# A change to a kernel

A Trainium2 kernel in Tile. Each change is traced through the code before it is run; then its result is given, and at the end why.

## The reference

~~~python
import numpy as np
import jax
import jax.numpy as jnp
def _softmax(x, axis=-1):
    return jax.nn.softmax(x, axis=axis)
def _gelu(x):
    return jax.nn.gelu(x, approximate=True)
def _silu(x):
    return jax.nn.silu(x)
def _sigmoid(x):
    return jax.nn.sigmoid(x)
def _layernorm(x, axis=-1, eps=1e-05):
    m = jnp.mean(x, axis=axis, keepdims=True)
    v = jnp.var(x, axis=axis, keepdims=True)
    return (x - m) / jnp.sqrt(v + eps)
def _scatter_add(tgt, idx, src, axis=0):
    return tgt.at[idx].add(src)
def _segment_sum(src, seg, n):
    return jax.ops.segment_sum(src, seg, n)
kernel_name = 'mk_gnn_resnorm_d1_gnn_r8_b32963'
def setup_inputs(seed: int=0):
    np.random.seed(seed)
    _w = jnp.asarray
    def _rec_inputs():
        import jax
        import jax.numpy as jnp
        _gk = jax.random.key(seed)
        x = -0.000202 + 1 * jax.random.normal(jax.random.fold_in(_gk, 1), (6250, 128), jnp.float32)
        src = jax.random.randint(jax.random.fold_in(_gk, 2), (100000,), 0, 6250, jnp.int32)
        dst = jax.random.randint(jax.random.fold_in(_gk, 3), (100000,), 0, 6250, jnp.int32)
        _o = jnp.argsort(dst, stable=True)
        src = src[_o]
        dst = dst[_o]
        edge_attr_4 = 0.000714719 + 1.00021 * jax.random.normal(jax.random.fold_in(_gk, 11), (100000, 4), jnp.float32)
        return (x, src, dst, edge_attr_4)
    x, src, dst, edge_attr_4 = _rec_inputs()
    def _L0_gnn_setup():
        import jax, jax.numpy as jnp
        import numpy as np
        N = 6250
        E = 100000
        H = 128
        ED = 4
        def layer_norm(x, g, b, eps=1e-05):
            mu = jnp.mean(x, axis=-1, keepdims=True)
            var = jnp.mean(jnp.square(x - mu), axis=-1, keepdims=True)
            return (x - mu) * jax.lax.rsqrt(var + eps) * g + b
        key = jax.random.key(seed)
        ks = jax.random.split(key, 12)
        def lin(k, fan_in, fan_out):
            bound = 1.0 / np.sqrt(fan_in)
            kw, kb = jax.random.split(k)
            W = jax.random.uniform(kw, (fan_in, fan_out), minval=-bound, maxval=bound, dtype=jnp.float32)
            b = jax.random.uniform(kb, (fan_out,), minval=-bound, maxval=bound, dtype=jnp.float32)
            return (W, b)
        node_features = jax.random.normal(ks[0], (N, H), dtype=jnp.float32)
        edge_index = jax.random.randint(ks[1], (2, E), 0, N, dtype=jnp.int32)
        edge_features = jax.random.normal(ks[2], (E, ED), dtype=jnp.float32)
        mW1, mb1 = lin(ks[3], 2 * H + ED, H)
        mW2, mb2 = lin(ks[4], H, H)
        uW1, ub1 = lin(ks[5], 2 * H, H)
        uW2, ub2 = lin(ks[6], H, H)
        ln_g = jnp.ones((H,), dtype=jnp.float32)
        ln_b = jnp.zeros((H,), dtype=jnp.float32)
        return {'node_features': node_features, 'edge_features': edge_features, 'mW1': mW1, 'mb1': mb1, 'mW2': mW2, 'mb2': mb2, 'uW1': uW1, 'ub1': ub1, 'uW2': uW2, 'ub2': ub2, 'ln_g': ln_g, 'ln_b': ln_b, 'edge_index': edge_index}
    _L0_gnn_all = _L0_gnn_setup()
    _L0_gnn_in = {k: v for k, v in _L0_gnn_all.items() if k in ('mW1', 'mb1', 'mW2', 'mb2', 'uW1', 'ub1', 'uW2', 'ub2', 'ln_g', 'ln_b')}
    del _L0_gnn_all
    return {'x': x, 'src': src, 'dst': dst, 'edge_attr_4': edge_attr_4, 'L0_gnn_mW1': _L0_gnn_in['mW1'], 'L0_gnn_mb1': _L0_gnn_in['mb1'], 'L0_gnn_mW2': _L0_gnn_in['mW2'], 'L0_gnn_mb2': _L0_gnn_in['mb2'], 'L0_gnn_uW1': _L0_gnn_in['uW1'], 'L0_gnn_ub1': _L0_gnn_in['ub1'], 'L0_gnn_uW2': _L0_gnn_in['uW2'], 'L0_gnn_ub2': _L0_gnn_in['ub2'], 'L0_gnn_ln_g': _L0_gnn_in['ln_g'], 'L0_gnn_ln_b': _L0_gnn_in['ln_b']}
def reference(x, src, dst, edge_attr_4, L0_gnn_mW1, L0_gnn_mb1, L0_gnn_mW2, L0_gnn_mb2, L0_gnn_uW1, L0_gnn_ub1, L0_gnn_uW2, L0_gnn_ub2, L0_gnn_ln_g, L0_gnn_ln_b):
    import jax
    import jax.numpy as jnp
    def _L0_gnn_ref(node_features, edge_features, mW1, mb1, mW2, mb2, uW1, ub1, uW2, ub2, ln_g, ln_b, edge_index):
        import jax, jax.numpy as jnp
        import numpy as np
        N = 6250
        E = 100000
        H = 128
        ED = 4
        def layer_norm(x, g, b, eps=1e-05):
            mu = jnp.mean(x, axis=-1, keepdims=True)
            var = jnp.mean(jnp.square(x - mu), axis=-1, keepdims=True)
            return (x - mu) * jax.lax.rsqrt(var + eps) * g + b
        src = edge_index[0]
        dst = edge_index[1]
        msg_in = jnp.concatenate([node_features[src], node_features[dst], edge_features], axis=1)
        h = jax.nn.silu(msg_in @ mW1 + mb1)
        messages = h @ mW2 + mb2
        aggregated = jax.ops.segment_sum(messages, dst, num_segments=N)
        upd_in = jnp.concatenate([node_features, aggregated], axis=1)
        u = jax.nn.silu(upd_in @ uW1 + ub1)
        updated = u @ uW2 + ub2
        return layer_norm(node_features + updated, ln_g, ln_b)
    edge_index = jnp.stack([src, dst])
    x = _layernorm(x + _L0_gnn_ref(x, edge_attr_4, L0_gnn_mW1, L0_gnn_mb1, L0_gnn_mW2, L0_gnn_mb2, L0_gnn_uW1, L0_gnn_ub1, L0_gnn_uW2, L0_gnn_ub2, L0_gnn_ln_g, L0_gnn_ln_b, edge_index), axis=-1)
    return x
~~~

## The kernel

This version passes the check below. Parts that the changes do not touch are left out, as marked.

~~~python
from contextlib import ExitStack
from bisect import bisect_right
from math import ceil, floor, prod, sqrt
import concourse.bass as bass
import concourse.tile as tile
from concourse import mybir
from concourse.masks import make_identity
from concourse._compat import with_exitstack
F32 = mybir.dt.float32
I32 = mybir.dt.int32
F16 = mybir.dt.float16
BF16 = mybir.dt.bfloat16
# ... lines 13 to 18 left out
P = 128
EPS = 1e-5
IN_RANGE = "indices of nodes, which the reference takes to be in range"
# ... lines 22 to 40 left out
):
    nc = tc.nc
    N, H = x.shape
    E, ED = edge_attr.shape
    assert H == P and mW1.shape[0] == 2 * H + ED
    NT = -(-N // P)
    NP = NT * P
    G = 8
    GE = G * P
    NG = -(-E // GE)
    assert NG <= P
    W = 80
# ... lines 53 to 57 left out
    KA = 9 * ED
    K1 = KB + KA
    RB = 2
    AHEAD = 4
    LEAD = 3
    PACE = 3.5
    NEAR = 2.5
    RAW = 5
    NM = 4
    NST = 3
    NC = 10
    EC = E // NC
    EQ = 80
    EJ = EC // EQ
    TI = -(-E // P)
    SQ = 112
    SK = NG * G // SQ
    assert NG % RB == 0 and EC * NC == E and EJ * EQ == EC and SQ * SK == NG * G
    BN = 4
    batches = [(BN * k, BN) for k in range(NT // BN - 1)]
    rest_t = NT - BN * len(batches)
    batches += [(NT - rest_t, rest_t - 2), (NT - 2, 2)]
# ... lines 80 to 86 stand in the diff
    GR = 4
    C = GE // GR
    GT = C // P
    R = QN * GR
    RS = -(-R // 32) * 32
    SORTED = 8
    S0 = 96
# ... lines 94 to 104 stand in the diff
    assert RS <= P and W <= S0 and S0 + G * ED == P and listed[RAW] == RAW
    def turn_of(g):
        return listed.index(g)
    def stage_of(g):
        return next((j for j, l in enumerate(listed) if l >= g), len(listed))
    def pair_stage(k):
# ... lines 111 to 116 stand in the diff
    def end_of(k):
        return min(sum(n for _, n in batches[: k + 1]) * P, N)
    assert all(end_of(made_for(g)) >= min(N, g * GE * N // E + W + 60) for g in range(NG))
    def ahead(g, n):
        i = listed.index(g) + n
        return listed[i] if i < len(listed) else NG
    def window(b, quarter):
        def edge(node, sign):
            q = node * GE / N
            return q + sign * (sqrt(16 * max(q - q * q / GE, 0.0) + SLACK) + 1.5)
        lo = max(floor(edge(b * P, -1)), quarter * QB)
        hi = min(ceil(edge(min(b * P + P - 1, N - 1), 1)) + 1, quarter * QB + QB)
        return lo, hi
    consts = ctx.enter_context(tc.tile_pool(name="consts", bufs=1))
    dram = ctx.enter_context(tc.tile_pool(name="dram", bufs=1, space=DRAM))
    def groups(n, g):
        return [(i, min(g, n - i)) for i in range(0, n, g)]
    def tiles_of(g):
        return min(G, TI - g * G)
    def batch_of(g):
        return next(k for k in range(NB) if g <= last[k])
    def bcast(name, row):
        t = consts.tile([P, H], F32, name=name)
# ... lines 140 to 142 left out
    def counted(ins, to, share=1.0):
        work_at.append(work_at[-1] + share * max(P, prod(to.shape[1:])))
        product_at.append(ins)
    def matmul(to, *operands, share=1.0, **flags):
        counted(nc.tensor.matmul(to, *operands, **flags), to, share)
    def transpose(to, *operands):
        counted(nc.tensor.transpose(to, *operands), to)
    edges = ExitStack()
    edges.enter_context(tc.manual_schedule())
    kept = edges.enter_context(tc.tile_pool(name="kept", bufs=1))
    gath = edges.enter_context(tc.tile_pool(name="gath", bufs=AHEAD + 2))
    work = edges.enter_context(tc.tile_pool(name="edge", bufs=2))
    node = edges.enter_context(tc.tile_pool(name="node", bufs=2))
    ps = edges.enter_context(tc.tile_pool(name="edge_ps", bufs=2, space=PSUM))
    ps1 = edges.enter_context(tc.tile_pool(name="one_ps", bufs=1, space=PSUM))
    start = ExitStack()
    first = start.enter_context(tc.tile_pool(name="first", bufs=1, side="right"))
    GH = G // 2
    def half_bank():
        return ps.tile([P, GH, P], F32, name="pre", bufs=3)
# ... lines 163 to 166 left out
    def bank():
        return ps1.tile([P, BN, P], F32, name="pn", bufs=2)
# ... lines 169 to 172 left out
    w1 = consts.tile([P, 2, H], F32, name="w1")
# ... lines 174 to 184 left out
    def load_first(k):
# ... lines 186 to 188 left out
        else:
            load_x(eng, k, first, name="xf", bufs=NX)
# ... lines 191 to 196 left out
    ident = consts.tile([P, P], F32, name="ident")
# ... lines 198 to 202 left out
    src_i = consts.tile([P, NG, G], I32, name="src_i")
# ... lines 204 to 211 left out
    sd = dram.tile([4, QN * GE], F16, name="sd")
    xt_d = dram.tile([NB, P, BN * P], F32, name="xt_d")
    near_d = dram.tile([NG, GE], F16, name="near_d")
    ea_d = dram.tile([3 * ED, NG * GE], BF16, name="ea_d")
# ... lines 216 to 246 left out
    dst_l = first.tile([P, GE], I32, name="dst_l")
    full, rest = divmod(E, GE)
    low = full // 32 * 32
    if rest:
        nc.vector.memset(dst_l[low:NG], N)
    nc.sync.dma_start(dst_l[:low], dst[: low * GE].rearrange("(p j) -> p j", j=GE))
    for k in range(low, full):
        nc.sync.dma_start(
            dst_l[k : k + 1], dst[k * GE : (k + 1) * GE].rearrange("(o j) -> o j", o=1)
        )
    if rest:
        nc.sync.dma_start(
            dst_l[full : full + 1, :rest], dst[full * GE :].rearrange("(o j) -> o j", o=1)
        )
    dst_t, dst_l = dst_l, dst_l[:NG]
    w_row = ps1.tile([P, W], F32, name="w_row")
    A = kept.tile([P, NT, H], F32, name="A")
    nc.vector.tensor_copy(w_row, w_row_i)
    p_rows = consts.tile([P, G], F32, name="p_rows")
    nc.vector.tensor_copy(p_rows, p_row_i)
    p_col = p_rows[:, 0:1]
    p_less = consts.tile([P, G], F32, name="p_less")
    nc.vector.tensor_scalar(p_less, p_row_i, -1.0, None, op0=OP.mult)
    part_i = first.tile([P, 1], I32, name="part_i")
# ... lines 271 to 277 stand in the diff
    zero = consts.tile([P, 1], F32, name="zero")
    nc.vector.memset(zero, 0.0)
    third_i = first.tile([P, 1], I32, name="third_i")
    nc.vector.tensor_scalar(third_i, p_row_i[:, 0:1], 43.0, None, op0=OP.mult)
    nc.vector.tensor_scalar(third_i, third_i, 7, None, op0=OP.logical_shift_right)
    third = consts.tile([P, 1], F32, name="third")
    nc.vector.tensor_copy(third, third_i)
    rel = consts.tile([P, NG, G], F32, name="rel")
    base_p = consts.tile([P, NG], F32, name="base_p")
    base_i = consts.tile([1, NG], I32, name="base_i")
    quarter_i = consts.tile([1, NG, GR], I32, name="quarter_i")
    off_i = consts.tile([1, NG], I32, name="off_i")
    bad_i = consts.tile([1, 1], I32, name="bad_i")
    rel_s = consts.tile([P, QN, G], F32, name="rel_s")
    apart = first.tile([R, 1], F32, name="apart")
    def to_row(col, n):
        pt = narrow()
        transpose(pt[0:1, :n], col, ident[:n, :n])
        return pt[0:1, :n]
    parts = {}
    def halves():
        return bank().rearrange("p i f -> p (i f)"), selected()
    def lists_1():
        base_c = first.tile([NG, 1], F32, name="base_c")
        nc.vector.tensor_copy(base_c, dst_l[:, 0:1])
        rel_t = first.tile([P, GE], F32, name="rel_n")
        rel_n = rel_t[:NG]
        nc.vector.tensor_scalar(rel_n, dst_l, base_c, None, op0=OP.subtract)
        rel_h = first.tile([P, GE], F16, name="rel_h")
# ... lines 307 to 309 left out
        nc.vector.tensor_tensor(
            by_quarter(rel_h[:NG]), by_quarter(rel_n),
            by_quarter(rel_n)[:, :, 0:1].to_broadcast([NG, GR, QB]), op=OP.subtract,
# ... lines 313 to 325 left out
                    sum(n for _, n in batches[: k + 1]) * P - W,
                )
    def lists_2():
        n = G // 2
        to = rel.rearrange("c g i -> c i g")
        for h, pt in enumerate(halves()):
            for i in range(n):
                at = (h * n + i) * P
                transpose(
                    pt[:, i * NG : (i + 1) * NG], parts["rel_n"][:, at : at + P], ident[:NG, :NG]
                )
            nc.vector.tensor_copy(
                to[:, h * n : h * n + n, :], pt[:, : n * NG].rearrange("c (i g) -> c i g", g=NG)
            )
        base_f = first.tile([1, NG], F32, name="base_f")
        nc.vector.tensor_copy(base_f, to_row(parts["base_c"], NG))
        quarter_f = first.tile([1, NG, GR], F32, name="quarter_f")
        pt = narrow()
        for u in range(GR):
            transpose(pt[0:1, u * NG : u * NG + NG], parts["begin"][:, u : u + 1], ident[:NG, :NG])
        nc.vector.tensor_copy(quarter_f, pt[0:1, : GR * NG].rearrange("o (r g) -> o g r", r=GR))
        parts.update(base_f=base_f, quarter_f=quarter_f)
# ... lines 348 to 354 stand in the diff
        nc.vector.tensor_sub(off, base_f, off)
        nc.vector.tensor_scalar(off_i, off, 0.0, float(AW - W), op0=OP.max, op1=OP.min)
        lim = first.tile([1, NG], F32, name="lim")
        nc.vector.tensor_copy(lim, ceil_i[:, G // 2 : G // 2 + NG])
        nc.vector.tensor_tensor(base_i, base_f, lim, op=OP.min)
        top = first.tile([1, NG], F32, name="top")
        nc.vector.tensor_scalar(top, lim, float(W - WQ), None, op0=OP.add)
        top_q = top[:, :, None].to_broadcast([1, NG, GR])
        quarter_f = parts["quarter_f"]
        low_f = first.tile([1, NG, GR], F32, name="low_f")
        nc.vector.tensor_tensor(low_f, quarter_f, top_q, op=OP.min)
        nc.vector.tensor_scalar(quarter_i, low_f, 3.0, None, op0=OP.mult)
        nc.vector.tensor_sub(quarter_f, quarter_f, low_f)
        parts.update(off=off, lim=lim)
    def rest_of_sources():
        src_n = parts["src_n"] = first.tile([SQ, SK, P], F32, name="src_n")
        nc.vector.tensor_copy(src_n[:, : SK - 1], src_l[:, 1:])
        k0 = 1
        for n, pt in zip((4, SK - 5), halves()):
            for k in range(n):
                transpose(pt[:, k * SQ : (k + 1) * SQ], src_n[:, k0 - 1 + k, :], ident[:SQ, :SQ])
            nc.vector.tensor_copy(src_s[:, k0 * SQ : (k0 + n) * SQ], pt[:, : n * SQ])
# ... lines 377 to 393 left out
    def check_3():
        off, lim = parts["off"], parts["lim"]
        worst = parts["worst"] = first.tile([1, 6], F32, name="worst")
        nc.vector.tensor_reduce(
            worst[:, 5:6], parts["quarter_f"].rearrange("o g r -> o (g r)"), AX.X, OP.max
        )
        nc.vector.tensor_reduce(worst[:, 1:2], off, AX.X, OP.min)
        nc.vector.tensor_scalar(worst[:, 1:2], worst[:, 1:2], -1.0, None, op0=OP.mult)
        nc.vector.tensor_reduce(worst[:, 2:3], off, AX.X, OP.max)
        nc.vector.tensor_scalar(worst[:, 2:3], worst[:, 2:3], float(W - AW), None, op0=OP.add)
        nc.vector.tensor_sub(lim, parts["base_f"], lim)
        nc.vector.tensor_reduce(worst[:, 3:4], lim, AX.X, OP.max)
    def check_4():
        worst = parts["worst"]
        nc.vector.tensor_reduce(worst[:, 4:5], to_row(apart, R), AX.X, OP.max)
        nc.vector.tensor_scalar(worst[:, 4:5], worst[:, 4:5], -SLACK, None, op0=OP.add)
        nc.vector.tensor_reduce(worst[:, 0:1], to_row(parts["far"][:, 0:1], NG), AX.X, OP.max)
        nc.vector.tensor_reduce(worst[:, 0:1], worst, AX.X, OP.max)
        nc.vector.tensor_scalar(bad_i, worst[:, 0:1], 0.0, None, op0=OP.is_gt)
    turn = edges.enter_context(tc.tile_pool(name="turn", bufs=1))
    ea_l = {}
    def attributes(c):
        t = turn.tile([EQ, EJ * ED], F32, name="ea_l")
        chunk = edge_attr[c * EC : (c + 1) * EC]
# ... lines 418 to 436 stand in the diff
    def by_node(t):
        return t[:NP].rearrange("(i p) f -> p i f", p=P)
    def turned_x(k, pt, pool, **kw):
        n = batches[k][1]
        for i in range(n):
            transpose(pt[:, i, :], xs[k][:, i, :], ident)
        xT[k] = pool.tile([P, BN * P], F32, **kw)
        nc.scalar.copy(xT[k][:, : n * P], pt[:, :n, :].rearrange("p i f -> p (i f)"))
    def product(k, part, pm):
        n = batches[k][1]
        for i in range(n):
            matmul(
                pm[:, i, :], xT[k][:, i * P : (i + 1) * P], w1[:, part, :], start=True, stop=True
            )
    b_f, b_p = {}, {}
    def make_b(k):
        i0, n = batches[k]
        pm = bank()
        product(k, 1, pm)
        tb = b_f[k] = turn.tile([P, BN, H], F32, name="tb")
        b_p[k] = turn.tile([P, BN, 3, H], BF16, name="tp")
        nc.vector.tensor_add(tb[:, :n], pm[:, :n], b1[:, None, :].to_broadcast([P, n, H]))
        nc.sync.dma_start(by_node(tab_b)[:, i0 : i0 + n, :], tb[:, :n])
    def part_b(k, step):
        i0, n = batches[k]
        f, p = b_f[k][:, :n], b_p[k][:, :n]
        if step in (0, 2):
            nc.scalar.copy(p[:, :, step // 2], f)
        if step == 1:
            nc.vector.tensor_sub(f, f, p[:, :, 0])
        if step == 3:
            nc.vector.tensor_sub(p[:, :, 2], f, p[:, :, 1])
            to = tab_p[: 3 * NP].rearrange("(i p s) f -> p i s f", p=P, s=3)
            nc.sync.dma_start(
                to[:, i0 : i0 + n].rearrange("p i s f -> p i (s f)"),
# ... lines 472 to 479 left out
    def turned_first(k):
# ... lines 481 to 483 left out
        else:
            turned_x(k, pt, first, name="xT", bufs=2)
# ... lines 486 to 505 left out
    for k in range(NM):
        mv.append(consts.tile([P, GR, H], BF16, name=f"mv{k}"))
    wa_f = first.tile([ED, H], F32, name="wa_f")
    wa_p = first.tile([ED, 3, 3, H], BF16, name="wa_p")
    def fill_weights(step):
        if step == 0:
            nc.sync.dma_start(wa_f, mW1[2 * H :])
            return
        for k in range(3):
            nc.vector.tensor_copy(wa_p[:, k], wa_f[:, None, :].to_broadcast([ED, 3, H]))
            if k < 2:
                nc.vector.tensor_sub(wa_f, wa_f, wa_p[:, k, 0])
        nc.sync.dma_start(
            w_d.rearrange("(a d) f -> d a f", d=ED), wa_p.rearrange("d j i f -> d (j i) f")
# ... lines 520 to 523 left out
    def fill_ends():
# ... lines 525 to 530 left out
        nc.sync.dma_start(ea_d[:, E:], none[: 3 * ED, : NG * GE - E])
    w2 = consts.tile([P, H], F32, name="w2")
    u1 = consts.tile([P, 2, H], F32, name="u1")
    u2 = consts.tile([P, H], F32, name="u2")
    mb2_row = consts.tile([1, H], F32, name="mb2_row")
    mb2_col = consts.tile([P, 1], F32, name="mb2_col")
    ub1_col = consts.tile([P, 1], F32, name="ub1_col")
    wc = consts.tile([P, H], F32, name="wc")
    bc_row = consts.tile([1, H], F32, name="bc_row")
    ub2_rows = consts.tile([P, H], BF16, name="ub2_rows")
    ones_16 = consts.tile([P, P], BF16, name="ones_16")
# ... lines 542 to 557 left out
    def merged():
# ... lines 559 to 561 left out
        nc.scalar.copy(w2t, pt[:, :H])
        pw = narrow()
        matmul(pw[:, :H], w2t, u1[:, 1, :], start=True, stop=True)
        nc.scalar.copy(wc, pw[:, :H])
        pb = narrow()
        matmul(pb[0:1, :H], mb2_col, u1[:, 1, :], start=True, stop=True)
        nc.scalar.copy(bc_row, pb[0:1, :H])
        rows = late.pop("rows")
        part = first.tile([96, H], BF16, name="ub2_part")
        nc.scalar.copy(ub2_rows[0:1], rows[0:1])
        nc.scalar.copy(part, rows)
        nc.vector.tensor_sub(rows, rows, part)
        nc.scalar.copy(ub2_rows[32:33], rows[32:33])
        nc.scalar.copy(part, rows)
# ... lines 576 to 579 left out
    for k in range(NST):
        stbuf.append(consts.tile([P, GE], BF16, name=f"st{k}"))
# ... lines 582 to 590 left out
    def numbers(of, eng, top):
        return nc.values_load_multi_w_load_instructions(
            of,
# ... lines 594 to 603 left out
    def load(g):
# ... lines 605 to 609 left out
        for u, at in enumerate(numbers(quarter_i[0:1, g], ENG.SP, 3 * NP)):
            nc.sync.dma_start(mv[turn_of(g) % NM][:KB, u], tab_p[bass.ds(at, KB), :])
        for k in range(KB, K1, 3 * ED):
            nc.sync.dma_start(
                stbuf[turn_of(g) % NST][k : k + 3 * ED], ea_d[:, g * GE : (g + 1) * GE]
            )
    oh, pre, xg, h_s = {}, {}, {}, {}
    def matrices(g):
# ... lines 618 to 620 left out
        nc.vector.tensor_scalar(
            stbuf[turn_of(g) % NST][:KB], near.pop(g), third[:KB], None, op0=OP.is_equal
# ... lines 623 to 630 left out
    def turned_rows(g):
        ga = rows.pop(g)
        xg[g] = first.tile([P, G, P], F32, name="xg", bufs=2)
        for h in range(2):
# ... lines 635 to 637 left out
            nc.scalar.copy(xg[g][:, cut_of(h, G)], px)
    def before_rows(g):
# ... lines 640 to 644 left out
        for i in range(tiles_of(g)):
            if i % GH == 0:
                pre[g].append(half_bank())
            to = pre[g][-1][:, i % GH, :]
            matmul(
                to, st[:, i, :], mv[turn_of(g) % NM][:, i // GT], start=True, stop=not raw, share=1 / 4
            )
            if raw:
                matmul(to, xg[g][:, i, :], w1[:, 0, :], start=False, stop=True)
        xg.pop(g, None)
    def hidden(g):
# ... lines 656 to 659 left out
        p = pre.pop(g)
        s = rows.pop(g) if g >= RAW else None
        for k, half in enumerate(p):
            i = cut_of(k, n)
            of = half[:, : i.stop - i.start]
            if s is not None:
                nc.vector.tensor_add(s[:, i], s[:, i], of)
                of = s[:, i]
            nc.scalar.activation(h[:, i], of, AF.Silu)
    def counted_of(t):
        return t[:, P : P + 2 * W].rearrange("p (a w) -> p a w", a=2)
    def counts(o, n, to):
        ones_of = o.rearrange("p i w -> p (i w)").bitcast(BF16)
        ones_of = ones_of.rearrange("p (i w s) -> p i w s", i=G, s=2)[:, :, :W, 1]
        for i in range(0, n, 2):
            matmul(
                to, ones_16, ones_of[:, i : i + 2], start=i == 0, stop=i + 2 >= n, share=1 / 4
            )
    def sums(g):
        n = tiles_of(g)
        h, o = h_s.pop(g) if g in h_s else hbuf[turn_of(g) % 2], oh.pop(g)
# ... lines 681 to 694 left out
    def open_batch(k):
# ... lines 696 to 698 left out
        if k:
            width = batches[k - 1][1] * P
            c0 = AW - width
            nc.scalar.copy(acc[k][:, :c0], acc[k - 1][:, width:])
            nc.scalar.copy(deg[k][:, :c0], deg[k - 1][:, width:])
        nc.scalar.copy(acc[k][:, c0:], zero.to_broadcast([P, AW - c0]))
        nc.scalar.copy(deg[k][:, c0:], zero[0:1].to_broadcast([1, AW - c0]))
    def count(g, pt):
        to = deg[batch_of(g)][:, bass.ds(offs[g], W)]
        for a in range(2):
            nc.vector.tensor_add(to, to, counted_of(pt)[0:1, a])
    def add(g, pt):
        k = batch_of(g)
        to = acc[k][:, bass.ds(offs[g], W)]
        nc.vector.tensor_add(to, to, pt[:, :W])
# ... lines 714 to 717 left out
    var = consts.tile([P, 2 * BN, 2], F32, name="var")
    nc.vector.memset(var, 1.0)
    pu, uT, y_sb, z_sb = {}, {}, {}, {}
    def moments(to, v, n):
        for i in range(n):
            st = node.tile([P, 6], F32, name="bn")
            nc.vector.bn_stats(st, v[:, i, :])
            nc.vector.bn_aggr(to[:, i, :], st)
    def node_x(k):
        n = batches[k][1]
        pu[k] = (bank().rearrange("p i f -> p (i f)") if k < NB - 1 else selected())[:, : n * P]
        matmul(pu[k], u1[:, 0, :], xT.pop(k)[:, : n * P], start=True, stop=False)
    def node_u(k):
# ... lines 731 to 733 left out
        p = pu.pop(k)
# ... lines 735 to 737 left out
        uT[k] = node.tile([P, BN, P], F32, name="uT", bufs=1)
        nc.scalar.activation(uT[k][:, :n].rearrange("p i f -> p (i f)"), p, AF.Silu, bias=ub1_col)
    def node_y(k):
        n = batches[k][1]
        u = uT.pop(k)
        py = bank()
# ... lines 744 to 749 left out
        y_sb[k] = node.tile([P, BN, H], F32, name="y", bufs=1)
# ... lines 751 to 760 left out
    def inverse(lo, hi, k=None):
        r = node.tile([P, 2, 2 * BN], F32, name="r")
        nc.scalar.activation(r[:, 0, lo:hi], var[:, lo:hi, 1], AF.Sqrt, bias=eps)
# ... lines 764 to 775 left out
    def scaled(to, v, r, lo, n):
        for i in range(n):
            nc.scalar.activation(
                to[:, i, :],
                v[:, i, :],
                AF.Identity,
                bias=r[:, 1, lo + i : lo + i + 1],
                scale=r[:, 0, lo + i : lo + i + 1],
            )
    def node_z(k, r):
        n = batches[k][1]
        y, z = y_sb.pop(k), z_sb[k]
# ... lines 788 to 792 left out
    def node_o(k, r):
        i0, n = batches[k]
        o = node.tile([P, BN, H], F32, name="o")
        scaled(o, z_sb.pop(k), r, BN, n)
# ... lines 797 to 802 left out
    def node_stage(j):
        for k in range(NB - 2):
            u = stage_of(last[k] + 1)
# ... lines 806 to 814 left out
        for k in range(2, NB):
            w = batches[k][1] * P
            if j == b_stage(k) - 1:
                xT[k] = node.tile([P, BN * P], F32, name="xB", bufs=1)
# ... lines 819 to 821 left out
            for step in (1, 3):
                if j == b_stage(k) + (step + 1) // 2:
                    part_b(k, step)
            if j == (stage_of(last[k] + 1) if k < NB - 2 else turn_of(last[k])) - 2:
# ... lines 826 to 828 left out
    def turned_lists():
        pt = selected()
        for f, of in enumerate((src_i, rel)):
            picked = first.tile([P, QN, G], F32, name="picked")
            nc.vector.tensor_copy(
                picked.rearrange("c (a u) i -> c a (u i)", u=2),
                of[:, Q0 : Q0 + QN // 2 * QD, :].rearrange("c (a u) i -> c a (u i)", u=QD)[
# ... lines 836 to 838 left out
            for u in range(GT):
                at = f * C + u * P
                transpose(
                    pt[:R, at : at + P],
# ... lines 843 to 846 left out
    def sort_steps():
        LR = GR.bit_length() - 1
        LC = C.bit_length() - 1
# ... lines 850 to 856 left out
        def cut(t, d, u, turn=False):
            v = t.rearrange("p (a x b) -> p a x b", x=2, b=1 << d)[:, :, u]
            return v[:, :, ::-1] if turn else v
        def make():
            pt = turned_lists()
            nc.vector.tensor_scalar(
                pos_i, pos_i, GE * P - 1, None, op0=OP.bitwise_and
# ... lines 864 to 874 left out
            nc.vector.tensor_scalar(src_q, pt[:R, :C], float(GE), None, op0=OP.add)
# ... lines 876 to 884 left out
        at = [0]
        def stage(d, turn, last):
            of = keys[:, at[0]]
            at[0] = 1 - at[0]
            to = natural if last else keys[:, at[0]]
            for u, op in ((0, OP.min), (1, OP.max)):
                nc.vector.tensor_tensor(cut(to, d, u), cut(of, d, 0), cut(of, d, 1, turn), op=op)
        def signed(s):
            nc.vector.tensor_scalar(natural, natural, sign[:, s : s + 1], None, op0=OP.mult)
        def across(x, turn):
            other = rel_q
            nc.vector.stream_shuffle(whole_q, whole, [p ^ x for p in range(32)])
            nc.vector.scalar_tensor_tensor(
                natural, other[:, ::-1] if turn else other, -1.0, natural, op0=OP.mult, op1=OP.max
            )
        def plain():
            nc.vector.tensor_scalar(keys[:, at[0]], natural, sign[:, 0:1], None, op0=OP.mult)
        todo = [make]
        for level in range(1, 11):
            if level > LC:
# ... lines 905 to 908 left out
                for x, turn, k in plan:
                    todo.append(lambda c=k if s is None else LR + k: signed(c))
                    s = k
                    todo.append(lambda x=x, turn=turn: across(x, turn))
                todo.append(plain)
            top = min(level, LC) - 1
            for d in range(top, -1, -1):
                turn = level <= LC and d == top and d > 0
                last = level >= LC and d == 0
                todo.append(lambda d=d, turn=turn, last=last: stage(d, turn, last))
        def spread():
            k = natural.bitcast(I32)
            U = dst_t[:R, : 4 * C].rearrange("r (f c) -> r f c", f=4)
            for f, (by, mask) in enumerate(((18, GE - 1), (10, P - 1), (7, G - 1), (0, P - 1))):
# ... lines 923 to 925 left out
            V = parts["rel_t"][:R].bitcast(F16)[:, : 4 * C].rearrange("r (f c) -> r f c", f=4)
# ... lines 927 to 937 left out
        def distance():
            nc.vector.tensor_scalar(
                node_i, natural.bitcast(I32), 18, None, op0=OP.logical_shift_right
            )
            q = keys[:, 0]
            nc.vector.tensor_scalar(
                q, node_i, -float(GE), GE / N, op0=OP.add, op1=OP.mult
            )
            d = natural
            nc.vector.scalar_tensor_tensor(
                d, pos_i, -1.0 / P, q, op0=OP.mult, op1=OP.add
            )
            nc.vector.tensor_mul(d, d, d)
            s = rel_i.bitcast(F32)
            nc.vector.tensor_scalar(s, q, 16.0 / GE, -16.0, op0=OP.mult, op1=OP.add)
            nc.vector.tensor_mul(s, s, q)
            nc.vector.tensor_add(d, d, s)
            nc.vector.tensor_reduce(apart, d, AX.X, OP.max)
        return todo + [check_1, check_2, spread, distance, check_3, check_4], turned_back
    sel = []
    def prepare():
        pool = edges.enter_context(tc.tile_pool(name="sel", bufs=1, side="right"))
# ... lines 960 to 966 stand in the diff
        }
        t["st"] = [pool.tile([P, HB], F32, name=f"st_s{k}") for k in range(2)]
        t["mv"] = [pool.tile([P, H], F32, name=f"mv_s{k}") for k in range(2)]
        t["at"] = [pool.tile([P, P], F32, name=f"at_s{k}") for k in range(2)]
        for m in t["st"]:
            nc.vector.memset(m[S0 - 32 : S0], 0.0)
        for m in t["mv"]:
            nc.vector.memset(m[S0 - 32 : S0], 0.0)
        for m in t["at"]:
            nc.vector.memset(m[:, :S0], 0.0)
        t["low"] = pool.tile([P, NT, H], BF16, name="A_low")
        t["first"] = pool.tile([P, AC + 1, 2, H], BF16, name="A_high")
        for i in range(G):
            for m in t["mv"]:
                nc.sync.dma_start(m[S0 + ED * i : S0 + ED * i + ED], mW1[2 * H :])
        sel.append(t)
    now = {}
    A_16 = A.rearrange("p i f -> p (i f)").bitcast(BF16).rearrange("p (i s f) -> p i s f", s=2, f=H)
    def parts_of(b):
        t = sel[0]
        upper = t["first"][:, b] if b < AC + 1 else A_16[:, b - AC - 1]
# ... lines 988 to 993 left out
    def split_high(c):
        a, upper, _ = piece(c)
        nc.scalar.copy(upper[:, :, 0], a)
    def split_middle(c):
        a, upper, _ = piece(c)
        nc.vector.tensor_sub(a, a, upper[:, :, 0])
        nc.scalar.copy(upper[:, :, 1], a)
# ... lines 1001 to 1003 left out
    def load_part(k, u):
        t = sel[0]
        q = by_sort[k]
        of = sd[:, q * GE : (q + 2) * GE].rearrange("f (g r c) -> f g r c", g=2, r=GR)[:, :, u, :]
        sc = now["sc", u] = t["sc"]()
        ar = now["ar", u] = t["ar"]()
        for f in range(2):
            nc.sync.dma_start(
                sc[:, f], of[f].rearrange("(o g) c -> o g c", o=1).to_broadcast([P, 2, QB])
            )
        nc.sync.dma_start(
            ar[:W], of[3].rearrange("(o g) c -> o g c", o=1).to_broadcast([W, 2, QB])
        )
        nc.sync.dma_start(
            ar[S0:], of[2].rearrange("(o g) c -> o g c", o=1).to_broadcast([P - S0, 2, QB])
        )
    def load_attributes(k):
        for v in range(2):
            nc.sync.dma_start(
                sel[0]["at"][v][:, S0:],
                edge_attr[(k + v) * GE : (k + v + 1) * GE].rearrange("(c a) d -> c (a d)", a=G),
            )
    def load_rows(k):
        for v, at in enumerate(numbers(base_i[0:1, k : k + 2], ENG.SP, NP)):
            need_offs(k + v)
            nc.sync.dma_start(sel[0]["mv"][v][:W], tab_b[bass.ds(at, W), :])
    def sorted_matrices(k, u):
        t = sel[0]
        nc.vector.tensor_scalar(
            t["st"][u % 2][:W], now["ar", u][:W].rearrange("p g c -> p (g c)"), p_col[:W], None,
            op0=OP.is_equal,
        )
        Oc = now["Oc", u] = t["Oc"]()
        nc.vector.tensor_scalar(
            Oc, now["sc", u][:, 1].rearrange("p g c -> p (g c)"), p_col, None, op0=OP.is_equal
        )
    def picks(u):
        key = now.pop(("sc", u))[:, 0].rearrange("p g c -> p (g c)")
        for part_r in range(2):
            O = sel[0]["O"]()
            for j in range(G // 2):
                r = part_r * (G // 2) + j
                if j < 2:
                    nc.vector.tensor_scalar(
                        O[:, j], key, p_rows[:, r : r + 1], None, op0=OP.is_equal
# ... lines 1049 to 1055 stand in the diff
    def attribute_part(u):
        t = sel[0]
        px = now["px", u] = bank().rearrange("p i f -> p (i f)")
        Oc = now.pop(("Oc", u))
        for v in range(2):
            cols = slice(v * QB, (v + 1) * QB)
            matmul(px[:, cols], t["at"][v], Oc[:, cols], start=True, stop=True)
    def attribute_rest(u):
        t = sel[0]
        px = now.pop(("px", u))
        nc.vector.scalar_tensor_tensor(
            t["st"][u % 2][S0:], now.pop(("ar", u))[S0:].rearrange("p g c -> p (g c)"),
            part[S0:], px[S0:], op0=OP.is_equal, op1=OP.mult,
        )
    def selections(u):
        t = sel[0]
        po = now["po", u] = selected()
        todo = []
        for v in range(2):
            cols = slice(v * QB, (v + 1) * QB)
            todo.append((po[:, cols], t["mv"][v], t["st"][u % 2][:, cols], 1.0))
        to = po.rearrange("p (g c) -> p g c", g=2)
        for part_r in range(2):
            O = now.pop(("O", u, part_r)).rearrange("p r (g c) -> p r g c", g=2)
            r0 = part_r * (G // 2)
            for b in range(NT):
                if r0 <= b % G < r0 + G // 2:
                    lo, hi = window(b, u)
                    if lo < hi:
                        cols = slice(lo - u * QB, hi - u * QB)
                        for a in parts_of(b):
                            todo.append((to[:, :, cols], a, O[:, b % G - r0, :, cols], 1 / 3))
        return todo
    def select(part_of):
        lo, hi = sum(shares[:part_of]), sum(shares[: part_of + 1])
        for u in range(GR):
            x, y = max(lo, u), min(hi, u + 1)
            if y - x > 1e-6:
# ... lines 1094 to 1097 left out
                for i in range(round((x - u) * n), round((y - u) * n)):
                    to, a, of, share = todo[i]
                    matmul(to, a, of, start=i == 0, stop=i == n - 1, share=share)
                if y > u + 1 - 1e-6:
                    sorted_hidden(u)
    def sorted_hidden(u):
        now["hT", u] = sel[0]["hT"]()
        nc.scalar.activation(now["hT", u], now.pop(("po", u)), AF.Silu)
    def turned_hidden(k, u):
# ... lines 1107 to 1111 left out
        hT = now.pop(("hT", u))
        for i in range(BN):
            transpose(px[:, i, :], hT[:, i * P : (i + 1) * P], ident)
        nc.scalar.copy(
# ... lines 1116 to 1134 left out
    def parts_ahead(j):
        for k in range(2, NB):
            for step in (0, 2):
                if j == b_stage(k) + 1 + step // 2:
                    part_b(k, step)
    def sorted_ahead(j):
        for k, u in units_at(j, load_at):
            load_part(k, u)
        for k in pair_at(j, ROWS):
            load_rows(k)
    def sorted_early(j):
        for k, u in units_at(j, match_at):
            sorted_matrices(k, u)
        for k, u in units_at(j, turn_at):
            turned_hidden(k, u)
        for _, u in units_at(j, part_at):
            attribute_part(u)
        slot(j, 0)
    def sorted_middle(j):
        for _, u in units_at(j, part_at):
            attribute_rest(u)
        for _, u in units_at(j, pick_at):
# ... lines 1157 to 1162 left out
    def sorted_late(j):
# ... lines 1164 to 1166 left out
        for k in pair_at(j, ATTR):
            load_attributes(k)
    def tables():
        steps = []
        def b_first(k):
            make_b(k)
            destinations(k)
        stages = [lists_1, lists_2, lists_3, rest_of_sources]
        def parts_first(*steps):
            for k, step in steps:
                part_b(k, step)
        stages += [lambda: b_first(0), lambda: parts_first((0, 0), (0, 1))]
        beside = [
            lambda: parts_first((0, 2), (0, 3)),
            lambda: b_first(1),
            lambda: parts_first((1, 0), (1, 1)),
            lambda: parts_first((1, 2), (1, 3)),
        ]
        turned_first(0)
        for k in range(NB):
            if k + 1 < NB:
                turned_first(k + 1)
                if 2 + NX <= k + 1 + NX < NB:
                    load_first(k + 1 + NX)
            make_a(k)
            for step in fills[2 * k : 2 * k + 2]:
                step()
# ... lines 1194 to 1200 stand in the diff
                if not steps:
                    steps, turned_back = sort_steps()
                beside.pop(0)()
                for step in steps[:3]:
                    step()
                steps = steps[3:]
        return steps, turned_back
    todo, turned_back = tables()
    tables_end = work_at[-1]
    open_batch(0)
    for g in range(2):
        load(g)
        matrices(g)
    load(2)
    for g in range(2):
        turned_rows(g)
    before_rows(0)
    hidden(0)
    for j, g in enumerate(listed):
        begun[g] = work_at[-1]
        if g == 2:
            weights()
        if g == 5:
            merged()
        if g == SORTED:
            turned_back()
            start.close()
            prepare()
        pieces = [g - SORTED] if 0 <= g - SORTED < 4 else []
# ... lines 1230 to 1240 stand in the diff
            fetch(ahead(g, AHEAD))
        if g + 2 < RAW:
            turned_rows(g + 2)
        load(ahead(g, LEAD))
        matrices(ahead(g, 2))
        for c in pieces:
            split_middle(c)
        if g < SORTED:
            n = -(-len(todo) // (SORTED - g))
            for step in todo[:n]:
                step()
            todo = todo[n:]
        if g == last[NB - 2] + 1:
            node_y(NB - 2)
        before_rows(ahead(g, 1))
        sorted_early(j)
        if g == last[NB - 2] + 1:
            r = inverse(0, 2 * BN, NB - 2)
            node_z(NB - 2, r)
            node_o(NB - 3, r)
        hidden(ahead(g, 1))
        if g == NG - 1:
            with_b(NB - 1)
            node_x(NB - 1)
        sorted_middle(j)
        for c in pieces:
            split_low(c)
        made = all_sums(j, g)
        slot(j, 1)
# ... lines 1270 to 1275 stand in the diff
    k = NB - 1
    n = batches[k][1]
    node_u(k)
    junk = node.tile([P, 1], F32, name="junk", bufs=1)
    nc.scalar.activation(junk, eps, AF.Sqrt)
    node_y(k)
    r = inverse(0, BN + batches[k - 1][1], k)
    node_z(k, r)
    node_o(k - 1, r)
    node_o(k, inverse(BN, BN + n))
    knots = [g for g in listed if g <= Q0 + 1 or g - 1 in by_sort or g > max(by_sort)]
    turns = [turn_of(g) for g in knots]
    for ins, g, i in paced:
        t = turn_of(g) + i / G
        t -= (PACE if g < NG - 2 else PACE - 1) + NEAR * max(0.0, 1 - (t - RAW - 1) / (2 * RAW))
        if g < RAW:
            until = tables_end * (G * g + i - 2) / (RAW * G - 2)
        else:
            k = bisect_right(turns, t) - 1
            share = (t - turns[k]) / (turns[k + 1] - turns[k])
            until = begun[knots[k]] + share * (begun[knots[k + 1]] - begun[knots[k]])
# ... lines 1297 to 1304 left out
    def update(pool, acc, deg, x_sb, xT):
        with ExitStack() as nodes:
            keep = nodes.enter_context(tc.tile_pool(name=f"keep{pool}", bufs=1))
            work = nodes.enter_context(tc.tile_pool(name=f"node{pool}", bufs=2))
            ps = nodes.enter_context(tc.tile_pool(name=f"node_ps{pool}", bufs=2, space=PSUM))
# ... lines 1310 to 1316 left out
            for i0, n in groups(NT, BG):
# ... lines 1318 to 1329 left out
                nc.scalar.activation(
                    uT[:, :n].rearrange("p i f -> p (i f)"), ps_u[:, : n * P], AF.Silu, bias=ub1_col
# ... lines 1332 to 1342 left out
            def inv_std(m, n):
                r = work.tile([P, 2, n], F32, name="r")
                nc.scalar.activation(r[:, 0, :], m[:, :, 1], AF.Sqrt, bias=eps)
# ... lines 1346 to 1360 left out
            for i0, n in groups(NT, BO):
# ... lines 1362 to 1367 left out
                for i in range(n):
                    nc.scalar.activation(
# ... lines 1370 to 1372 left out
                        bias=r[:, 1, i : i + 1],
                        scale=r[:, 0, i : i + 1],
# ... lines 1375 to 1382 left out
                for i in range(n):
                    nc.scalar.activation(
# ... lines 1385 to 1387 left out
                        bias=rz[:, 1, i : i + 1],
                        scale=rz[:, 0, i : i + 1],
                    )
                store(o, i0, n)
    bad = nc.values_load(bad_i[0:1, 0:1], min_val=0, max_val=1,
                         skip_runtime_bounds_check_because="the result of a comparison")
    with tc.If(bad > 0):
        with tc.tile_pool(name="all", bufs=1) as whole:
# ... lines 1396 to 1402 left out
            general(
                tc, tab_a, tab_b, src_i, rel, base_p, ea_d, p_col, ident, mW1, acc_all, deg_all
            )
            xT_all = whole.tile([P, NP], F32, name="xT_all")
            with tc.tile_pool(name="turned", bufs=2, space=PSUM) as turned:
# ... lines 1408 to 1412 left out
def general(tc, tab_a, tab_b, src_i, rel, base_p, ea_d, p_col, ident, mW1, acc, deg):
    nc = tc.nc
    NP, H = tab_a.shape
    _, NG, G = src_i.shape
    ED = ea_d.shape[0] // 3
    GE = G * P
# ... lines 1419 to 1421 left out
    with ExitStack() as es:
        dram = es.enter_context(tc.tile_pool(name="g_dram", bufs=1, space=DRAM))
        keep = es.enter_context(tc.tile_pool(name="g_keep", bufs=1))
        ps = es.enter_context(tc.tile_pool(name="g_ps", bufs=1, space=PSUM))
# ... lines 1426 to 1436 left out
        we = keep.tile([ED, H], F32, name="we")
# ... lines 1438 to 1447 left out
        with tc.For_i(0, NG, 1) as g:
# ... lines 1449 to 1454 left out
            ea_g = keep.tile([ED, GE], F32, name="ea_g")
            ea_p = keep.tile([ED, 3, GE], BF16, name="ea_p")
            nc.sync.dma_start(
                ea_p, ea_d[:, bass.ds(g * GE, GE)].rearrange("(s d) e -> d s e", d=ED)
            )
            nc.vector.tensor_tensor(ea_g, ea_p[:, 0], ea_p[:, 1], op=OP.add)
            nc.vector.tensor_tensor(ea_g, ea_g, ea_p[:, 2], op=OP.add)
# ... lines 1462 to 1486 left out
                before = keep.tile([P, P], F32, name="before")
# ... lines 1488 to 1544 left out
~~~

## The check

Each version is built for the chip and then run in the instruction-level simulator with its race detector on. The run must end, and the outputs must be finite and agree with the reference within bounds. A version can fail by a data race, a semaphore race, a deadlock, NaN or inf, wrong values, a read of memory that it has not written, or a refusal by the build. The simulator fills memory that was never written with NaN and refuses most reads of bytes that still belong to an earlier tile. Tile gives a tile its slot at its first write; tiles of one tag take their slots in the order in which the code first writes them, while other ready work may be reordered; a deadlock over slots is found when the kernel is built.

## Change 1, to the kernel above

~~~diff
--- before.py
+++ after.py
@@ -80,7 +80,7 @@
     NB = len(batches)
     last = [G * k + G for k in range(NB - 2)] + [NG - 4, NG - 1]
     assert rest_t == 5 and last[NB - 3] == NG - 10
-    Q0, QD, QN = 18, 8, 20
+    Q0, QD, QN = 18, 7, 22
     firsts = [Q0 + QD * q for q in range(QN // 2)]
     by_sort = {k + u: 2 * q + u for q, k in enumerate(firsts) for u in range(2)}
     listed = [g for g in range(NG) if g not in by_sort]
@@ -94,11 +94,11 @@
     HB = GE // 2
     QB = GE // GR
     SPAN = QD - 2
-    shares = (0.3, 0.3, 0.4, 0.25, 0.375, 0.375, 0.35, 0.3, 0.35, 0.35, 0.35, 0.3)
+    shares = (0.3, 0.35, 0.35, 0.45, 0.55, 0.5, 0.5, 0.35, 0.35, 0.3)
     assert len(shares) == 2 * SPAN and abs(sum(shares) - GR) < 1e-6
-    load_at, match_at, pick_at = (9, 8, 6, 5), (8, 7, 5, 4), (8, 6, 5, 3)
-    part_at, turn_at = (7, 6, 4, 3), (4, 3, 1, 0)
-    ROWS, ATTR = 7, 8
+    load_at, match_at, pick_at = (8, 6, 5, 4), (7, 5, 4, 3), (7, 5, 4, 3)
+    part_at, turn_at = (6, 4, 3, 2), (3, 2, 1, 0)
+    ROWS, ATTR = 6, 7
     SLACK = 400.0
     AC = NT // 4
     LISTS = 3
@@ -111,6 +111,8 @@
         return turn_of(k - 1)
     def b_stage(k):
         return stage_of(G * k - G // 2) - ROWS - 1
+    def rows_stage(c):
+        return stage_of(c * EC // GE) - LEAD - 4
     def made_for(g):
         stage = pair_stage(g - by_sort[g] % 2) - ROWS if g in by_sort else turn_of(g) - LEAD - 2
         return max(k for k in range(NB) if k < 2 or b_stage(k) < stage)
@@ -271,7 +273,9 @@
     nc.vector.tensor_scalar(part_i, p_row_i[:, 0:1], 2, None, op0=OP.logical_shift_right)
     part = consts.tile([P, 1], F32, name="part")
     nc.vector.tensor_scalar(part, part_i, -float(S0 // ED), None, op0=OP.add)
-    ones = consts.tile([P, P], F32, name="ones")
+    one_row = first.tile([1, P], F32, name="one_row")
+    nc.vector.memset(one_row, 1.0)
+    ones = consts.tile([P, 1], F32, name="ones")
     nc.vector.memset(ones, 1.0)
     eps = consts.tile([P, 1], F32, name="eps")
     nc.vector.memset(eps, EPS)
@@ -348,7 +352,7 @@
     def lists_3():
         base_f = parts["base_f"]
         p_b = narrow()
-        matmul(p_b[:, :NG], ones[0:1, :], base_f, start=True, stop=True)
+        matmul(p_b[:, :NG], one_row, base_f, start=True, stop=True)
         nc.vector.tensor_scalar(base_p, p_b[:, :NG], p_col, None, op0=OP.add)
         off = first.tile([1, NG], F32, name="off")
         nc.vector.tensor_copy(off, floor_i)
@@ -418,19 +422,22 @@
         nc.sync.dma_start(t, chunk.rearrange("(q j) d -> q (j d)", q=EQ))
         ea_l[c] = t
     ea_p = {}
-    def attribute_high(c):
-        ea_p[c] = turn.tile([EQ, 3, ED, EJ], BF16, name="ea_p")
+    def attribute_row_part(c, step):
         of = ea_l[c].rearrange("q (j d) -> q d j", d=ED)
-        nc.scalar.copy(ea_p[c][:, 0], of)
-        nc.vector.tensor_sub(of, of, ea_p[c][:, 0])
-    def attribute_low(c):
-        of = ea_l.pop(c).rearrange("q (j d) -> q d j", d=ED)
-        nc.scalar.copy(ea_p[c][:, 1], of)
-        nc.vector.tensor_sub(ea_p[c][:, 2], of, ea_p[c][:, 1])
-    def attribute_rows(c):
-        t = ea_p.pop(c).rearrange("q i d j -> q (i d) j")
-        to = ea_d[:, c * EC : (c + 1) * EC]
-        nc.sync.dma_start(to.rearrange("a (q j) -> q a j", q=EQ), t)
+        if step == 0:
+            ea_p[c] = turn.tile([EQ, 3, ED, EJ], BF16, name="ea_p")
+        t = ea_p[c]
+        if step in (0, 2):
+            nc.scalar.copy(t[:, step // 2], of)
+        if step == 1:
+            nc.vector.tensor_sub(of, of, t[:, 0])
+        if step == 3:
+            nc.vector.tensor_sub(t[:, 2], of, t[:, 1])
+        if step == 4:
+            to = ea_d[:, c * EC : (c + 1) * EC]
+            nc.sync.dma_start(
+                to.rearrange("a (q j) -> q a j", q=EQ), t.rearrange("q i d j -> q (i d) j")
+            )
     def destinations(g):
         near[g] = work.tile([P, GE], F16, name="near")[:KB]
         nc.sync.dma_start(near[g], near_d[g : g + 1].to_broadcast([KB, GE]))
@@ -960,7 +967,7 @@
         t = {
             "O": lambda: pool.tile([P, G // 2, HB], BF16, name="O", bufs=4),
             "sc": lambda: pool.tile([P, 2, 2, QB], F16, name="sc", bufs=2),
-            "ar": lambda: pool.tile([P, 2, QB], F16, name="ar", bufs=2),
+            "ar": lambda: pool.tile([P, 2, QB], F16, name="ar", bufs=3),
             "Oc": lambda: pool.tile([P, HB], F32, name="Oc", bufs=2),
             "h": lambda: pool.tile([P, 2, G, H], F32, name="h_s"),
             "hT": lambda: pool.tile([P, HB], F32, name="hT"),
@@ -1049,7 +1056,7 @@
                     )
                 else:
                     nc.scalar.activation(O[:, j], key, AF.Square, bias=p_less[:, r : r + 1])
-            nc.scalar.activation(O[:, 2:], O[:, 2:], AF.Relu, bias=ones[:, 0:1], scale=-1.0)
+            nc.scalar.activation(O[:, 2:], O[:, 2:], AF.Relu, bias=ones, scale=-1.0)
             now["O", u, part_r] = O
     def selected():
         return ps1.tile([P, HB], F32, name="po")
@@ -1194,7 +1201,8 @@
             if k == 4:
                 attributes(0)
             if 6 <= k < 9:
-                (attribute_high, attribute_low, attribute_rows)[k - 6](0)
+                for step in ((0, 1), (2, 3), (4,))[k - 6]:
+                    attribute_row_part(0, step)
             if k >= LISTS and k - LISTS < len(stages):
                 stages[k - LISTS]()
             elif k >= LISTS:
@@ -1230,11 +1238,11 @@
         for c in pieces:
             split_high(c)
         for c in range(1, NC):
-            at = stage_of(max(1, c * EC // GE - 9))
+            at = rows_stage(c)
             if j == at:
                 attributes(c)
             if at < j < at + 4:
-                (attribute_high, attribute_low, attribute_rows)[j - at - 1](c)
+                attribute_row_part(c, (0, 1, 3)[j - at - 1])
         parts_ahead(j)
         sorted_ahead(j)
         if g + AHEAD >= RAW:
@@ -1270,6 +1278,10 @@
         for k, pt in made:
             add(k, pt)
         sorted_late(j)
+        for c in range(1, NC):
+            at = rows_stage(c)
+            if at + 1 < j < at + 4:
+                attribute_row_part(c, (2, 4)[j - at - 2])
         node_stage(j)
         if g == last[NB - 2]:
             node_u(NB - 2)
~~~

### Trace

1. The diff, in order.
- `QD, QN` become 7, 22: `firsts`, `by_sort`, `listed`, `R`, `rel_s`, `picked` and `sd` follow.
- `shares`, `load_at`, `match_at`, `pick_at`, `part_at`, `turn_at`, `ROWS` and `ATTR` are new.
- `rows_stage(c)` is new.
- `ones` shrinks to [P,1]; `one_row` [1,P] goes into `first`, and `lists_3` uses it as stationary operand.
- The three attribute functions become `attribute_row_part(c, step)`.
- `ar` gets 3 slots. The Relu bias becomes `ones`.
- `tables` and the main loop call the new steps, two of them after `sorted_late`.

2. Shapes. NG = 98, NT = 49, NB = 13. `firsts` = 18, 25, ..., 88, so 22 groups are sorted and `listed` has 76. R = 88, RS = 96, both within 128. The slice `Q0 : Q0 + QN // 2 * QD` ends at 95 of 98, and 77 divides by 7. `picked` has 176 columns = 88·2, which fits GT = 2. `dst_t[:R, :4*C]` needs 1024 columns and has 1024. `to_row(apart, R)` needs 88 columns. These fit.

3. Shares. SPAN = 5, so ten entries. Running sums: .30, .65 | 1.0, 1.45 | 2.0, 2.5 | 3.0, 3.35 | 3.7, 4.0. The assert holds. `select` uses tolerances of 1e-6 and rounding, so float residue at 1.0, 2.0 and 3.0 loses no matmul in the printed lines.

4. `slot` is left out. The old `turn_at` fits selections on the SPAN stages before the pair stage, so offsets 5..1 are taken here. Unit 0 ends at offset 4 first half, unit 1 at 3 first half, unit 2 at 2 first half, unit 3 at 1 second half. `turn_at` = 3, 2, 1, 0 runs in `sorted_early`, later than each `sorted_hidden`. `po` and `hT` therefore hold one unit at a time.

5. Are `O`'s 4 slots enough? Picks run in `sorted_middle` at 7, 5, 4, 3. Unit 2 at offset 4 needs unit 0's two tiles, last read at 4 first half. Unit 3 at 3 needs unit 1's, read by 3 first half. The next pair's unit 0 at 7 is this pair's offset 2, after unit 2 ended there. The next unit 1 comes at offset 0, after unit 3. Each reader precedes the reuse.

6. `sc` (2 slots) lives from load 8, 6, 5, 4 to pick 7, 5, 4, 3: units 1 and 2 overlap, then 2 and 3, then 3 and the next unit 0. Two at most. `ar` lives to `attribute_rest` at 6, 4, 3, 2: at offset 4 units 1, 2, 3 are alive; at 3 units 2, 3 and the next 0. Three are needed, which `bufs=3` supplies. `Oc` lives from match to part at 6, 4, 3, 2: at offset 4 units 1 and 2, at 3 units 2 and 3, at 2 unit 3 and the next 0. Two suffice.

7. Could `st`, `mv` or `at` be overwritten early? The two `st` matmuls head each unit's `todo`. Unit 2 rewrites st0 at offset 4 early; unit 0 read it at 5. Unit 3 rewrites st1 at 3 early; unit 1 read it at 4 second half. Unit 1's `attribute_rest` is at 4 middle, before its first matmul at 4 second half; units 2 and 3 likewise. Rows load at 6, this pair's offset 1, after unit 3's `mv` read at 2 and before 5. Attributes load at 7 late (offset 2), after unit 3's `attribute_part` there. Program order is right, and the tile framework supplies the waits.

8. First pair: pair stage 17. Its first load is stage 9, after `prepare` at 8; its first selection is stage 12, after the pieces of stages 8..11. Last pair: stage 67.

9. `made_for` assert. Batch k is required from g = 8k-2 on for the full batches. For a listed g, turn-5 exceeds `stage_of(8k-4) - 7`. For a sorted g the pair's predecessor is at least 8k-4, giving -6 against -7. Tail: g = 86 gives 66-5 = 61 > 57, and g = 92 gives 65 > 63. The assert holds. Suspect pair 60/61: rows load at 47-6 = 41, while `make_b(8)` runs at the end of stage 41. Group 61 needs about row 3904+80, with margin 4044, against 4096 rows already made. No unwritten row is reached on this data.

10. Parts of `tab_p`: `part_b` step 3 is at b+2 and b < turn-5, while `load(g)` is at turn-3. Write precedes read.

11. Attribute chunks. `rows_stage` gives 2, 11, 18, 26, 31, 39, 46, 53, 60. Steps run at+1: 0; at+2: 1, then 2 late; at+3: 3, then 4 late. The order 0..4 is kept, and each subtraction reads a rounded part already written. The least spacing is 5, so single-slot `ea_l` and `ea_p` are free again. c = 1: step 4 at stage 5 late, `load(9)` at 6. c = 5: at 34, `load(48)` at 35. c = 9: at 63, `load(87)` at 64. Chunk 0 gets (0,1), (2,3), (4) at k = 6, 7, 8. In-place `of` is fp32 and the outputs bf16, as formerly.

12. `one_row` is memset before `lists_3`; `first` closes only at g = 8. K = 1, [1,128] against [1,98]: legal, output 128×98 fp32, within a 2 KiB bank. Bias [P,1] is legal: the Trainium skill's ScalarE page allows a per-partition pointer operand. Other users of `ones` may lie in left-out lines and cannot be judged.

13. Pairs now move against the batches. Pairs 25/26 and 81/82 come at the stages of 24 and 80, and 32/33 and 88/89 straddle a boundary. Is `acc[k+1]` opened between them? The opening call lies in left-out lines (perhaps after `add`). Node work is keyed by `stage_of(last[k] + 1)`: for k = 3 that is stage 28, after the pair at 27; for k = 2, 23 after 22. The printed parts stay consistent. `last[NB-2]` = 94 and 95 are listed.

14. `pn` has two slots. `turned_hidden` fills and empties one, `attribute_part` holds one to `sorted_middle`, and a held `pu` would take the other. Since the turn's tile is emptied first, two slots can serve; the exact stages of `node_x` are left out.

15. Space: `ar` adds 1024 bytes per partition, `rel_s` 64, while `ones` gives back 480. Growth is about 0.6 KiB with the selection pool open; `one_row` adds 512 before that. The total cannot be formed.

16. No fault follows from the printed lines. The riskiest access is `load_rows(60)` for group 61 reading `tab_b` beside the later `make_b(8)`, closed by the assert on `end_of(made_for(g))`. The remaining risk is the batch crossing of pairs and the SBUF total, the latter of which would first show at the build. The forecast is a pass.

Verdict before the run: it passes the check (chance of passing: 77 in 100).

### Result

The version passed the check. It also gave the right result on a Trainium2 chip.

## Why change 1 passed

A near version produced NaN or inf:

~~~text
NonfiniteError: ea_d_127 has 2112 nan elements, 17.1875%
~~~

From that version to this one:

~~~diff
--- before.py
+++ after.py
@@ -112,4 +112,6 @@
     def b_stage(k):
         return stage_of(G * k - G // 2) - ROWS - 1
+    def rows_stage(c):
+        return stage_of(c * EC // GE) - LEAD - 4
     def made_for(g):
         stage = pair_stage(g - by_sort[g] % 2) - ROWS if g in by_sort else turn_of(g) - LEAD - 2
@@ -1237,5 +1239,5 @@
             split_high(c)
         for c in range(1, NC):
-            at = stage_of(max(1, c * EC // GE - 10))
+            at = rows_stage(c)
             if j == at:
                 attributes(c)
@@ -1278,5 +1280,5 @@
         sorted_late(j)
         for c in range(1, NC):
-            at = stage_of(max(1, c * EC // GE - 10))
+            at = rows_stage(c)
             if at + 1 < j < at + 4:
                 attribute_row_part(c, (2, 4)[j - at - 2])
~~~

The tightest place is the hand-over of attribute chunks through `ea_d`. `attribute_row_part(c, 4)` writes a chunk late in stage `at + 3`, while `load(ahead(g, LEAD))` reads earlier within a stage, three stages before the group's turn. The write must therefore fall at least one stage before that load. `rows_stage(c)` subtracts `LEAD + 4` = 7 stages, so step 4 always lands one stage ahead.

The near version counted ten groups back, not stages. For c = 5, `c * EC // GE` is 48 and the start was `stage_of(38)` = 32. Groups 39, 40, 46 and 47 are sorted and take no stage, so only 6 stages remain before turn 38. Step 4 came late in stage 35, after the same stage's `load(48)`. Group 48 ends at edge 50176 and chunk 5 begins at 50000, so 176 columns × 12 rows = 2112 elements were unwritten. That is 17.1875% of 12 × 1024, exactly the message.

The printed version starts chunk 5 at stage 31 and writes it late in 34. The rule comes from the code's program order. The message confirms the count without naming the instruction, so `load(48)` is the likely reader.

The trace in hindsight. The forecast was right. Step 11 decided it: starts 2, 11, 18, 26, 31, 39, 46, 53, 60 recount correctly, and chunk 5 is written at 34 before `load(48)` at 35. Step 16 ranks `load_rows(60)` as riskiest; its assert does hold, but the near run points to the one-stage attribute margin of step 11.

Steps 4 to 8 assume offsets from `pair_at`, `units_at` and `slot`, which are left out. Steps 13 to 15 leave the batch opening, the `pn` tiles and the space total open; the result settles these for this input, as well as any hidden user of `ones`. Step 16's remark that either doubt would show at the build was a guess.

To carry over. When a producer's start is set by counting groups but the loop skips some groups, convert the distance to loop stages for every chunk. Check that the last write precedes the consumer's load within the stage too.
